# Reordering the tail of the attention phase and the start of the shared FFN: PSUM banks for the second-last chunk's transposes, routing stages, and weight splits on the vector queue

A Trainium2 kernel in raw Bass, reviewed for correctness before it was run.

## The reference

~~~python
import numpy as np
import jax
import jax.numpy as jnp
def _softmax(x, axis=-1):
    return jax.nn.softmax(x, axis=axis)
def _gelu(x):
    return jax.nn.gelu(x, approximate=True)
def _silu(x):
    return jax.nn.silu(x)
def _sigmoid(x):
    return jax.nn.sigmoid(x)
def _layernorm(x, axis=-1, eps=1e-05):
    m = jnp.mean(x, axis=axis, keepdims=True)
    v = jnp.var(x, axis=axis, keepdims=True)
    return (x - m) / jnp.sqrt(v + eps)
def _scatter_add(tgt, idx, src, axis=0):
    return tgt.at[idx].add(src)
def _segment_sum(src, seg, n):
    return jax.ops.segment_sum(src, seg, n)
kernel_name = 'mk_decoder_preln_d1_seqx_r4_1216a4'
def setup_inputs(seed: int=0):
    np.random.seed(seed)
    _w = jnp.asarray
    def _rec_inputs():
        import jax
        import jax.numpy as jnp
        _rk = jax.random.key(seed)
        x = 7.22e-05 + 1 * jax.random.normal(jax.random.fold_in(_rk, 1), (4, 1024, 256), jnp.float32)
        _lenS = 1024 - jax.random.randint(jax.random.fold_in(_rk, 7), (4,), 0, max(1, 1024 // 4) + 1, jnp.int32)
        _lenS2 = 77 - jax.random.randint(jax.random.fold_in(_rk, 8), (4,), 0, max(1, 77 // 4) + 1, jnp.int32)
        _ctx_1024P = jax.random.normal(jax.random.fold_in(_rk, 11), (4, 16, 256), jnp.float32)
        _ctx_1024c = jax.random.dirichlet(jax.random.fold_in(_rk, 511), 0.3 * jnp.ones((16,), jnp.float32), (4, 77))
        _ctx_1024t = jnp.einsum('bsk,bkd->bsd', _ctx_1024c, _ctx_1024P)
        _ctx_1024t = _ctx_1024t * jax.lax.rsqrt(jnp.mean(jnp.square(_ctx_1024t)) + 1e-12) * 0.953939
        ctx_1024 = 4.13588e-05 + 0.999923 * (_ctx_1024t + 0.3 * jax.random.normal(jax.random.fold_in(_rk, 611), (4, 77, 256), jnp.float32))
        return (x, ctx_1024)
    x, ctx_1024 = _rec_inputs()
    def _L0_attn_setup():
        import jax, jax.numpy as jnp
        import numpy as np
        import math
        H = 16
        EPS = 1e-06
        def _apply_kernel(x, orf):
            m, d_k = orf.shape
            proj = jnp.einsum('bhld,md->bhlm', x, orf) / d_k ** 0.25
            norm = jnp.sum(x * x, axis=-1, keepdims=True) / (2.0 * math.sqrt(d_k))
            return (jnp.exp(proj - norm) + EPS) / math.sqrt(m)
        key = jax.random.key(seed)
        ks = jax.random.split(key, 10)
        B, L, D, m = (4, 1024, 256, 64)
        d_k = D // H
        s = 1.0 / math.sqrt(D)
        return {'x': jax.random.normal(ks[0], (B, L, D), jnp.float32), 'Wq': jax.random.normal(ks[1], (D, D), jnp.float32) * s, 'bq': jax.random.normal(ks[2], (D,), jnp.float32) * s, 'Wk': jax.random.normal(ks[3], (D, D), jnp.float32) * s, 'bk': jax.random.normal(ks[4], (D,), jnp.float32) * s, 'Wv': jax.random.normal(ks[5], (D, D), jnp.float32) * s, 'bv': jax.random.normal(ks[6], (D,), jnp.float32) * s, 'Wo': jax.random.normal(ks[7], (D, D), jnp.float32) * s, 'bo': jax.random.normal(ks[8], (D,), jnp.float32) * s, 'orf': jax.random.normal(ks[9], (m, d_k), jnp.float32)}
    _L0_attn_all = _L0_attn_setup()
    _L0_attn_in = {k: v for k, v in _L0_attn_all.items() if k in ('Wq', 'bq', 'Wk', 'bk', 'Wv', 'bv', 'Wo', 'bo', 'orf')}
    del _L0_attn_all
    def _L0_xattn_setup():
        import jax, jax.numpy as jnp
        import numpy as np
        C = 256
        B, SQ, SKV = (4, 512, 512)
        key = jax.random.key(seed)
        ks = jax.random.split(key, 10)
        s = 1.0 / np.sqrt(C)
        return {'x': jax.random.normal(ks[0], (B, SQ, C), jnp.float32), 'content_embeddings': jax.random.normal(ks[1], (B, SKV, C), jnp.float32), 'Wq': jax.random.normal(ks[2], (C, C), jnp.float32) * s, 'bq': jnp.zeros((C,), jnp.float32), 'Wk': jax.random.normal(ks[3], (C, C), jnp.float32) * s, 'bk': jnp.zeros((C,), jnp.float32), 'Wv': jax.random.normal(ks[4], (C, C), jnp.float32) * s, 'bv': jnp.zeros((C,), jnp.float32), 'Wo': jax.random.normal(ks[5], (C, C), jnp.float32) * s, 'bo': jnp.zeros((C,), jnp.float32)}
    _L0_xattn_all = _L0_xattn_setup()
    _L0_xattn_in = {k: v for k, v in _L0_xattn_all.items() if k in ('Wq', 'bq', 'Wk', 'bk', 'Wv', 'bv', 'Wo', 'bo')}
    del _L0_xattn_all
    def _L0_ffn_setup():
        import jax, jax.numpy as jnp
        import numpy as np
        HIDDEN = 256
        MOE_FF = 128
        SHARED_FF = 704
        NUM_EXPERTS = 16
        TOP_K = 2
        NORM_TOPK = True
        key = jax.random.key(seed)
        ks = jax.random.split(key, 8)
        s = 0.02
        return {'layer_input': jax.random.normal(ks[0], (1, 512, HIDDEN), dtype=jnp.float32), 'gate_w': jax.random.normal(ks[1], (NUM_EXPERTS, HIDDEN), dtype=jnp.float32) * s, 'w_gate_up': jax.random.normal(ks[2], (NUM_EXPERTS, HIDDEN, 2 * MOE_FF), dtype=jnp.float32) * s, 'w_down': jax.random.normal(ks[3], (NUM_EXPERTS, MOE_FF, HIDDEN), dtype=jnp.float32) * s, 'shared_w_gate': jax.random.normal(ks[4], (SHARED_FF, HIDDEN), dtype=jnp.float32) * s, 'shared_w_up': jax.random.normal(ks[5], (SHARED_FF, HIDDEN), dtype=jnp.float32) * s, 'shared_w_down': jax.random.normal(ks[6], (HIDDEN, SHARED_FF), dtype=jnp.float32) * s, 'shared_gate_w': jax.random.normal(ks[7], (1, HIDDEN), dtype=jnp.float32) * s}
    _L0_ffn_all = _L0_ffn_setup()
    _L0_ffn_in = {k: v for k, v in _L0_ffn_all.items() if k in ('gate_w', 'w_gate_up', 'w_down', 'shared_w_gate', 'shared_w_up', 'shared_w_down', 'shared_gate_w')}
    del _L0_ffn_all
    return {'x': x, 'ctx_1024': ctx_1024, 'L0_attn_Wq': _L0_attn_in['Wq'], 'L0_attn_bq': _L0_attn_in['bq'], 'L0_attn_Wk': _L0_attn_in['Wk'], 'L0_attn_bk': _L0_attn_in['bk'], 'L0_attn_Wv': _L0_attn_in['Wv'], 'L0_attn_bv': _L0_attn_in['bv'], 'L0_attn_Wo': _L0_attn_in['Wo'], 'L0_attn_bo': _L0_attn_in['bo'], 'L0_attn_orf': _L0_attn_in['orf'], 'L0_xattn_Wq': _L0_xattn_in['Wq'], 'L0_xattn_bq': _L0_xattn_in['bq'], 'L0_xattn_Wk': _L0_xattn_in['Wk'], 'L0_xattn_bk': _L0_xattn_in['bk'], 'L0_xattn_Wv': _L0_xattn_in['Wv'], 'L0_xattn_bv': _L0_xattn_in['bv'], 'L0_xattn_Wo': _L0_xattn_in['Wo'], 'L0_xattn_bo': _L0_xattn_in['bo'], 'L0_ffn_gate_w': _L0_ffn_in['gate_w'], 'L0_ffn_w_gate_up': _L0_ffn_in['w_gate_up'], 'L0_ffn_w_down': _L0_ffn_in['w_down'], 'L0_ffn_shared_w_gate': _L0_ffn_in['shared_w_gate'], 'L0_ffn_shared_w_up': _L0_ffn_in['shared_w_up'], 'L0_ffn_shared_w_down': _L0_ffn_in['shared_w_down'], 'L0_ffn_shared_gate_w': _L0_ffn_in['shared_gate_w']}
def reference(x, ctx_1024, L0_attn_Wq, L0_attn_bq, L0_attn_Wk, L0_attn_bk, L0_attn_Wv, L0_attn_bv, L0_attn_Wo, L0_attn_bo, L0_attn_orf, L0_xattn_Wq, L0_xattn_bq, L0_xattn_Wk, L0_xattn_bk, L0_xattn_Wv, L0_xattn_bv, L0_xattn_Wo, L0_xattn_bo, L0_ffn_gate_w, L0_ffn_w_gate_up, L0_ffn_w_down, L0_ffn_shared_w_gate, L0_ffn_shared_w_up, L0_ffn_shared_w_down, L0_ffn_shared_gate_w):
    import jax
    import jax.numpy as jnp
    def _L0_attn_ref(x, Wq, bq, Wk, bk, Wv, bv, Wo, bo, orf):
        import jax, jax.numpy as jnp
        import numpy as np
        import math
        H = 16
        EPS = 1e-06
        def _apply_kernel(x, orf):
            m, d_k = orf.shape
            proj = jnp.einsum('bhld,md->bhlm', x, orf) / d_k ** 0.25
            norm = jnp.sum(x * x, axis=-1, keepdims=True) / (2.0 * math.sqrt(d_k))
            return (jnp.exp(proj - norm) + EPS) / math.sqrt(m)
        B, L, D = x.shape
        d_k = D // H
        def split(y):
            return y.reshape(B, L, H, d_k).transpose(0, 2, 1, 3)
        q = split(x @ Wq.T + bq)
        k = split(x @ Wk.T + bk)
        v = split(x @ Wv.T + bv)
        q_phi = _apply_kernel(q, orf)
        k_phi = _apply_kernel(k, orf)
        kv = jnp.einsum('bhlm,bhld->bhmd', k_phi, v)
        ksum = jnp.sum(k_phi, axis=2)
        num = jnp.einsum('bhlm,bhmd->bhld', q_phi, kv)
        den = jnp.einsum('bhlm,bhm->bhl', q_phi, ksum)
        out = num / den[..., None]
        out = out.transpose(0, 2, 1, 3).reshape(B, L, D)
        return out @ Wo.T + bo
    def _L0_xattn_ref(x, content_embeddings, Wq, bq, Wk, bk, Wv, bv, Wo, bo):
        import jax, jax.numpy as jnp
        import numpy as np
        C = 256
        B, SQ, SKV = (4, 512, 512)
        queries = x @ Wq.T + bq
        keys = content_embeddings @ Wk.T + bk
        values = content_embeddings @ Wv.T + bv
        scale = 1.0 / jnp.sqrt(jnp.asarray(C, x.dtype))
        scores = jnp.einsum('bqc,bkc->bqk', queries, keys) * scale
        attn = jax.nn.softmax(scores, axis=-1)
        attended = jnp.einsum('bqk,bkc->bqc', attn, values)
        out = x + attended
        return out @ Wo.T + bo
    def _L0_ffn_ref(layer_input, gate_w, w_gate_up, w_down, shared_w_gate, shared_w_up, shared_w_down, shared_gate_w):
        import jax, jax.numpy as jnp
        import numpy as np
        HIDDEN = 256
        MOE_FF = 128
        SHARED_FF = 704
        NUM_EXPERTS = 16
        TOP_K = 2
        NORM_TOPK = True
        B, S, D = layer_input.shape
        x = layer_input.reshape(-1, D)
        N = x.shape[0]
        shared = jax.nn.silu(x @ shared_w_gate.T) * (x @ shared_w_up.T) @ shared_w_down.T
        shared = shared * jax.nn.sigmoid(x @ shared_gate_w.T)
        logits = x @ gate_w.T
        probs = jax.nn.softmax(logits.astype(jnp.float32), axis=-1)
        rw, sel = jax.lax.top_k(probs, TOP_K)
        if NORM_TOPK:
            rw = rw / rw.sum(axis=-1, keepdims=True)
        rw = rw.astype(x.dtype)
        combine = jnp.zeros((N, NUM_EXPERTS), x.dtype).at[jnp.arange(N)[:, None], sel].set(rw)
        gu = jnp.einsum('nd,edf->nef', x, w_gate_up)
        g, h = jnp.split(gu, 2, axis=-1)
        h = jax.nn.silu(g) * h
        expert_out = jnp.einsum('nef,efd,ne->nd', h, w_down, combine)
        out = expert_out + shared
        return out.reshape(B, S, D)
    x = x + _L0_attn_ref(_layernorm(x, axis=-1), L0_attn_Wq, L0_attn_bq, L0_attn_Wk, L0_attn_bk, L0_attn_Wv, L0_attn_bv, L0_attn_Wo, L0_attn_bo, L0_attn_orf)
    x = x + _L0_xattn_ref(_layernorm(x, axis=-1), ctx_1024, L0_xattn_Wq, L0_xattn_bq, L0_xattn_Wk, L0_xattn_bk, L0_xattn_Wv, L0_xattn_bv, L0_xattn_Wo, L0_xattn_bo)
    x = x + _L0_ffn_ref(_layernorm(x, axis=-1), L0_ffn_gate_w, L0_ffn_w_gate_up, L0_ffn_w_down, L0_ffn_shared_w_gate, L0_ffn_shared_w_up, L0_ffn_shared_w_down, L0_ffn_shared_gate_w)
    return x
_drawn_inputs = setup_inputs
def setup_inputs(seed=0):
    import zlib
    import numpy as np
    out = dict(_drawn_inputs(seed))
    spreads = {'L0_xattn_bq': (0.0, 0.55),
     'L0_xattn_bk': (0.0, 0.8),
     'L0_xattn_bv': (0.0, 0.1),
     'L0_xattn_bo': (0.0, 0.1)}
    factors = {'L0_attn_bq': 8.0,
     'L0_attn_bk': 8.0,
     'L0_ffn_gate_w': 8.0,
     'L0_ffn_w_gate_up': 8.0,
     'L0_ffn_w_down': 8.0,
     'L0_ffn_shared_w_gate': 6.174,
     'L0_ffn_shared_w_up': 6.003,
     'L0_ffn_shared_w_down': 6.062,
     'L0_ffn_shared_gate_w': 8.0}
    for name, (base, spread) in spreads.items():
        noise = np.random.default_rng([zlib.crc32(name.encode()), seed]).standard_normal(out[name].shape)
        drawn = base * np.exp(spread * noise) if base else spread * noise
        out[name] = jnp.asarray(drawn.astype(out[name].dtype))
    for name, factor in factors.items():
        out[name] = (out[name] * factor).astype(out[name].dtype)
    return out
~~~

## The kernel before

This version passed the check below.

Parts that the change does not touch are left out, as marked.

~~~python
from contextlib import ExitStack
import concourse.bass as bass
from concourse import mybir
F32 = mybir.dt.float32
F32R = mybir.dt.float32r
I32 = mybir.dt.int32
ALU = mybir.AluOpType
ACT = mybir.ActivationFunctionType
AX_X = mybir.AxisListType.X
P = 128
B, L, D = 4, 1024, 256
H, DK, M = 16, 16, 64
SKV = 77
E, FF, SFF = 16, 128, 704
T = B * L // P
TPC = 4
CH = T // TPC
CT = TPC * P
KD = D // P
HV = H * (DK + 1)
HV2 = 2 * (DK + 1)
PAIRS = H // 2
SF = [P] * (SFF // P) + ([SFF % P] if SFF % P else [])
NF = len(SF)
SW = (NF - 1) * P
assert 2 * SF[-1] == P
CB = 5
CS = 3
ST = (2 * T * P + E * (P - 1)) // P
ST = -(-ST // 8) * 8
EW = KD * 2 * FF + D
KEPS = 1e-6
LN_EPS = 1e-5
NFIRST = 4
NPREP = 2
NLATE = 4
# ... lines 37 to 41 left out
def decoder_layer(nc, x, ctxT, wqT, bq, wkT, bk, wvT, bv, woT, bo, orfT,
                  xwq, xbq, xwkT, xbk, xwvT, xbv, xwoT, xbo,
                  gwT, wgu, wdn, sgT, suT, sdT, ident_d, tri_d, normblk_d, desc16_d, iota_d, out):
    slots_x = nc.dram_tensor("slots_x", (ST * P, D), F32, kind="Internal").ap()
    slots_y = nc.dram_tensor("slots_y", (ST * P, D), F32, kind="Internal").ap()
    with ExitStack() as ctx:
        def sb(name, shape, dt=F32):
            return ctx.enter_context(nc.sbuf_tensor(name, shape, dt))[tuple(slice(None) for _ in shape)]
        def sem(name):
            return ctx.enter_context(nc.semaphore(name))
        def bank(name):
            return ctx.enter_context(nc.psum_tensor(name, [P, 512], F32))
        X = sb("X", [P, T, D])
        XN3 = sb("XN3", [P, T * D])
        GW = sb("GW", [P, KD, E + 1])
        R = sb("R", [P, 4 * M])
        IDENT = sb("IDENT", [P, P])
        TRI = sb("TRI", [P, P])
        ONES = sb("ONES", [P, P])
        EPS = sb("EPS", [P, P])
        BQK = sb("BQK", [P, 2, KD])
        XB = sb("XB", [P, 3, KD])
        BVR = sb("BVR", [P, D])
        BOR = sb("BOR", [P, D])
        XBOR = sb("XBOR", [P, D])
        HALF = sb("HALF", [P, 4])
        DEN = sb("DEN", [P, TPC, H])
        REC = sb("REC", [P, TPC, H])
        SMX = sb("SMX", [P, 3, TPC])
        LOG = sb("LOG", [P, T, E + 1])
        RW = sb("RW", [P, 2, T])
        SIG = sb("SIG", [P, T])
        SLOT = sb("SLOT", [P, 2, T], I32)
        EID = sb("EID", [P, ST], I32)
        SMALL = sb("SMALL", [P, 12, T])
        DESC = sb("DESC", [P, E])
        IOTA = sb("IOTA", [P, ST])
        lnbuf = [[sb(f"ln{n}_{w}", [P, TPC] + s) for w, s in (("st", [6]), ("mv", [2]), ("ve", []), ("rstd", []))]
                 for n in range(3)]
        WQO = sb("WQO", [P, 2, KD, D])
        with ExitStack() as early:
            def eb(name, shape):
                return early.enter_context(nc.sbuf_tensor(name, shape, F32))[tuple(slice(None) for _ in shape)]
            ARENA = eb("ARENA", [P, E * EW])
            XT = eb("XT", [P, KD, T * P])
            SG = eb("SG", [P, KD, SW])
            SU = eb("SU", [P, KD, SW])
            SGU = eb("SGU", [P, KD, P])
            SD = eb("SD", [P, NF, D])
            XWO = eb("XWO", [P, KD, D])
            VP = eb("VP", [P, B, D])
            PROBT = eb("PROBT", [P, CT])
            WKV = eb("WKV", [P, 2, KD, D])
            KVN = eb("KVN", [P, 2, B * HV])
            GK = eb("GK", [P, KD, B * SKV])
            GQ = eb("GQ", [P, B * SKV])
            SOFT = eb("SOFT", [P, 3, TPC * SKV])
# ... lines 99 to 104 left out
        SPLIT = sb("SPLIT", [P, kvn0 + 2 * B * HV + (KD + 1) * B * SKV + 3 * TPC * SKV])
        XS = SPLIT[:, x0:g0].rearrange("p (k n) -> p k n", k=KD)
        GLO = SPLIT[:, g0:u0].rearrange("p (k n) -> p k n", k=KD)
        ULO = SPLIT[:, u0:gu0].rearrange("p (k n) -> p k n", k=KD)
        GULO = SPLIT[:, gu0:d0].rearrange("p (k n) -> p k n", k=KD)
        DLO = SPLIT[:, d0:free0].rearrange("p (f n) -> p f n", f=NF)
        KDT = ARENA[:, 0:4096].rearrange("p (b q n) -> p b q n", b=2, q=4)
        QPHI = ARENA[:, 4096:8192].rearrange("p (i n) -> p i n", i=8)
        XBQ = ARENA[:, 2048:2048 + KD * P].rearrange("p (k n) -> p k n", k=KD)
        X1H, X1L = (SPLIT[:, 9216 + 1024 * i:10240 + 1024 * i].rearrange("p (h n) -> p h n", h=KD) for i in range(2))
        WKVH = SPLIT[:, 11264:12288].rearrange("p (w k n) -> p w k n", w=2, k=KD)
        WKVL = SPLIT[:, wkv0:kvn0].rearrange("p (w k n) -> p w k n", w=2, k=KD)
# ... lines 117 to 119 left out
        XN = ARENA[:, 8192:9216].rearrange("p (j d) -> p j d", j=TPC)
        X2T = ARENA[:, 9216:10240].rearrange("p (h n) -> p h n", h=KD)
        AT = ARENA[:, 10240:11264].rearrange("p (h n) -> p h n", h=KD)
        ATT = ARENA[:, 11264:12288].rearrange("p (j d) -> p j d", j=TPC)
        WEXP = ARENA.rearrange("p (e n) -> p e n", e=E)
        VEXT = XN3[:, 0:8 * HV].rearrange("p (b j n) -> p b j n", b=2, j=TPC)
        KPHI = XN3[:, 2176:4224].rearrange("p (b n) -> p b n", b=2)
        n0 = 4224
        CTXT = XN3[:, n0:n0 + 616].rearrange("p (h n) -> p h n", h=KD)
        KT = XN3[:, n0 + 616:n0 + 1232].rearrange("p (h n) -> p h n", h=KD)
        VT = XN3[:, n0 + 1232:n0 + 1848].rearrange("p (h n) -> p h n", h=KD)
        XWQ, XWK, XWV = (XN3[:, n0 + 1848 + 512 * i:n0 + 2360 + 512 * i].rearrange("p (h n) -> p h n", h=KD)
                         for i in range(3))
        VSUM = XN3[:, 7608:7608 + HV]
        XN3T = XN3[:, :].rearrange("p (t d) -> p t d", t=T)
        ZERO = ARENA[:, 4096:6144]
        KVX = KVN[:, 0, :].rearrange("p (b n) -> p b n", b=B)
        NB = KVN[:, 1, :].rearrange("p (b n) -> p b n", b=B)
        HT = [KVN[:, i // 2, 512 * (i % 2):512 * (i % 2) + 512] for i in range(3)]
        SDIF, PEXP, PROB = (SOFT[:, i, :].rearrange("p (j n) -> p j n", j=TPC) for i in range(3))
        WQ, WO, WK, WV = WQO[:, 0], WQO[:, 1], WKV[:, 0], WKV[:, 1]
        spare = WKV[:, :, :, :].rearrange("p w k n -> p (w k n)")
        KVXB = spare[:, 0:HV]
        GKB = spare[:, 272:272 + KD * 80].rearrange("p (k n) -> p k n", k=KD)
        GQB = spare[:, 432:432 + SKV]
        VPB = spare[:, 512:512 + D]
        SIL = [WQO[:, i].rearrange("p k n -> p (k n)") for i in range(2)]
# ... lines 147 to 152 left out
        HTH = [SPLIT[:, a:a + CT] for a in (h2, kvn0, kvn0 + CT)]
        HTL = [SPLIT[:, h2 + CT:h2 + 2 * CT], XS[:, 0, 0:CT], XS[:, 1, 0:CT]]
        WSPLIT = [p for f in range(NF - 1) for p in ((SG[:, :, f * P:f * P + P], gate_hi[f], GLO[:, :, f * P:f * P + P]),
# ... lines 156 to 158 left out
        NW = 2 * NF - 1
# ... lines 160 to 165 left out
        TMP = [ARENA[:, 4096 + 512 * i:4608 + 512 * i] for i in range(5)]
        CUM = [ARENA[:, 6656 + 768 * i:7424 + 768 * i].rearrange("p (t e) -> p t e", e=E) for i in range(2)]
        GE = ARENA[:, 0:ST * E].rearrange("p (s e) -> p s e", e=E)
        XE = XN3[:, 0:1024].rearrange("p (b d) -> p b d", b=4)
        XET = XN3[:, 1024:1536].rearrange("p (b d) -> p b d", b=2)
        ESIL = XN3[:, 1536:1792].rearrange("p (b d) -> p b d", b=2)
        HE = XN3[:, 1792:2048].rearrange("p (b d) -> p b d", b=2)
        HET = XN3[:, 2048:2304].rearrange("p (b d) -> p b d", b=2)
        YE = XN3[:, 2304:3328].rearrange("p (b d) -> p b d", b=4)
        YG = XN3[:, 4096:8192].rearrange("p (b d) -> p b d", b=16)
# ... lines 176 to 410 left out
        def _(act):
            with nc.allow_non_contiguous_dma(reason="a few hundred bias values"):
                for dst, src in ((IDENT[:, :], ident_d), (BQK[:, 1, :], bk.rearrange("(k p) -> p k", p=P)),
                                 (BVR[:, :], bv[None, :].to_broadcast((P, D))), (BQK[:, 0, :], bq.rearrange("(k p) -> p k", p=P))):
                    act.dma_start(dst, src).then_inc(ld_first, 16)
            def exp_k(c, j, par):
                for half in range(2):
                    n = TPC * c + j
                    act.wait_ge(kf_ps, 2 * n + half + 1)
                    if half == 0:
                        wait(act, kv_ps, n - 1)
                    act.activation(KPHI[:, j % 2, 512 * half:512 * half + 512], pF[half][:, :], ACT.Exp).then_inc(k_exp, 1)
            def square(c, dst, bias, ps, lin, sq, qs=range(4)):
                for q in qs:
                    if q < 2:
                        act.wait_ge(lin, 2 * c + q + 1)
                        act.activation(dst[64:128, q, :], dst[0:64, q, :], ACT.Square).then_inc(sq, 1)
                    else:
                        r = 64 * (q % 2)
                        act.wait_ge(ps, 2 * c + 2)
                        act.activation(dst[0:64, q, :], pK[1][r:r + 64, :], ACT.Identity, bias=bias[r:r + 64, 1:2])
                        act.activation(dst[64:128, q, :], pK[1][r:r + 64, :], ACT.Square, bias=bias[r:r + 64, 1:2]).then_inc(sq, 1)
            def front(c, par):
                act.wait_ge(t1_ps, 2 * c + 1)
                wait(act, xt_save[par], 16 * ((c - par) // 2))
                act.copy(X1T[:, par, 0, :], pT[0][:, :]).then_inc(t1_a, 1)
                for h, s in enumerate((t1_a, t1_d)):
                    act.wait_ge(s, c + 1)
                    act.copy(r32(X1H[:, h, :]), X1T[:, par, h, :]).then_inc(x1_hi, 1)
# ... lines 440 to 458 left out
            body1(1, 0, 1)
            with act.Fori(1, B) as b:
                body1(2 * b, 2 * b - 1, 0)
                body1(2 * b + 1, 2 * b, 1)
            body1(None, CH - 1, 0)
            def exp_q(c, lo, hi):
                for i in range(lo, hi):
                    act.wait_ge(qf_ps, 8 * c + i + 1)
                    act.activation(QPHI[:, i, :], pF[i % 2][:, :], ACT.Exp).then_inc(q_exp, 1)
            def body2(c, d, e):
                if c is not None:
# ... lines 470 to 480 left out
                if e is not None:
                    act.wait_ge(t3_ps, 2 * e + 1)
                    act.wait_ge(xt_save[0], 16 * (B + e))
                    act.copy(X3T[:, 0, :], pF[0][:, :]).then_inc(t3_a, 1)
                if d is not None:
                    act.wait_ge(pt_ps, d + 1)
                    act.copy(PROBT[0:SKV, :], pT[0][0:SKV, :]).then_inc(pt_ev, 1)
                if c is not None:
                    act.wait_ge(at_ps, 2 * c + 1)
                    act.copy(AT[:, 0, :], pT[0][:, :]).then_inc(at_a, 1)
            act.wait_ge(zeroed, 160)
            body2(0, None, None)
            body2(1, 0, None)
            with act.Fori(1, B) as b:
                body2(2 * b, 2 * b - 1, 2 * b - 2)
                body2(2 * b + 1, 2 * b, 2 * b - 1)
            def silu(u, f):
                i = NF * u + f
                act.wait_ge(g_ps, i + 1)
                wait(act, h_rdy, i - 1)
                act.activation(SIL[f % 2][P - SF[f]:P, :], pK[f % 2][0:SF[f], :], ACT.Silu).then_inc(silu_rdy, 1)
            def copy_x3(e, bank):
                act.wait_ge(t3_ps, 2 * e + 1)
                act.wait_ge(xt_save[0], 16 * (B + e))
                act.copy(X3T[:, 0, :], bank[:, :]).then_inc(t3_a, 1)
            d = CH - 1
            copy_x3(d - 1, pF[0])
            silu(0, 0)
            act.wait_ge(t2_ps, 2 * d + 1)
            act.copy(X2T[:, 0, :], pT[0][:, :]).then_inc(t2_a, 1)
            silu(0, 1)
            act.wait_ge(s_dif, d + 1)
            act.activation(PEXP, SDIF, ACT.Exp, scale=float(D) ** -0.5).then_inc(s_exp, 1)
            silu(0, 2)
            act.wait_ge(pt_ps, d + 1)
            act.copy(PROBT[0:SKV, :], pT[0][0:SKV, :]).then_inc(pt_ev, 1)
            silu(0, 3)
            copy_x3(d, pT[0])
            silu(0, 4)
            act.wait_ge(probe_max, 1)
            act.activation(SIG[:, :], LOG[:, :, E], ACT.Exp, scale=-1.0).then_inc(rt_a, 1)
            act.activation(TMP[1], TMP[0], ACT.Exp).then_inc(rt_a, 1)
            silu(0, 5)
            act.wait_ge(o_ps, 2 * CH)
            for f in range(NF):
                silu(1, f)
                for w, w_h, _ in WSPLIT[3 * f:3 * f + 3]:
                    act.copy(r32(w_h), w).then_inc(w_hi, 1)
            def split_x(u):
                act.copy(r32(x_hi(u)), x_whole(u)).then_inc(x_hi_rdy, 1)
            def silu_s(u, f):
                act.wait_ge(h_lo, NF * (u - CS) + f + 1)
                silu(u, f)
            def h_split(u, f):
# ... lines 535 to 544 left out
            silu(2, 1)
            split_x(CS)
            for f in range(2, NF):
                silu(2, f)
            with act.Fori(CS, CB) as u:
                shared_s(u)
            def copy_xt(s, k):
# ... lines 552 to 562 left out
            for s in range(8):
# ... lines 564 to 566 left out
                if s >= 3:
                    copy_y(s - 3, s - 3, (s - 3) // 4)
            with act.Fori(1, ST // 8) as g:
                for k in range(8):
                    copy_xt(8 * g + k, k)
# ... lines 572 to 574 left out
            for s in range(ST - 3, ST):
                copy_y(s, s, s // 4)
            with act.Fori(CB, CH - 1) as u:
                shared_s(u)
            shared_s(CH - 1)
        @block.tensor
        def _(pe):
            def mm(out_, lhsT, rhs, start=True, stop=True, **kw):
                return pe.matmul(out_, lhsT, rhs, start=start, stop=stop, **kw)
            def split_mm(dst, w, x, start, stop):
                for i, (a, b) in enumerate(((w[0], x[0]), (w[1], x[0]), (w[0], x[1]))):
                    last = mm(dst, r32(a), r32(b), start=start and i == 0, stop=stop and i == 2, skip_group_check=True)
                return last
# ... lines 588 to 613 left out
            def k_feat(c, j, par):
                for half in range(2):
# ... lines 616 to 619 left out
                    for q in range(2):
                        last = mm(pF[half][:, 256 * q:256 * q + 256], KDT[:, par, 2 * half + q, j * P:j * P + P], R[:, :])
                    last.then_inc(kf_ps, 1)
            def kv(c, j, par):
# ... lines 624 to 663 left out
            for m in range(KD):
                project(pF[m], XWK, ctx_t, m).then_inc(prep_ps, 1)
            for m in range(KD):
                project(pO[m], XWV, ctx_t, m).then_inc(prep_ps, 1)
# ... lines 668 to 697 left out
            def q_feat(c, lo, hi):
                for i in range(lo, hi):
                    pe.wait_ge(q_sq, 4 * c + i // 2 + 1)
                    if i < 2:
                        wait(pe, (t3_a, t3_d)[i], c - 2)
                    if i >= 2:
                        pe.wait_ge(q_exp, 8 * c + i - 1)
                    mm(pF[i % 2][:, :], R[:, P * (i % 2):P * (i % 2) + P], KDT[:, 0, i // 2, :]).then_inc(qf_ps, 1)
            def num(c, p):
                if p == 0:
# ... lines 708 to 752 left out
            def out_x(c, d):
# ... lines 754 to 762 left out
                for j in range(TPC):
                    last = mm(dst(j), PROBT[0:SKV, j * P:j * P + P], VPB[0:SKV, :], start=False, stop=(j % 2 == 1),
                              skip_group_check=True)
                    if j % 2:
                        last.then_inc(o_ps, 1)
            def t3(c, e, h, bank=pF):
                pe.wait_ge(ln[2][4], TPC * (e + 1))
                if c is not None:
# ... lines 771 to 774 left out
            def router(d):
                pe.wait_ge(t3_a, d + 1)
                pe.wait_ge(t3_d, d + 1)
                pe.wait_ge(r_ev, d + 1)
                for j in range(TPC):
# ... lines 780 to 783 left out
            def body2(c, d, e):
                if c is not None:
                    q_feat(c, 2, 4)
                for p in range(PAIRS):
# ... lines 788 to 795 left out
                    if e is not None and p == PAIRS - 2:
                        t3(c, e, 0)
                if d is not None:
                    prob_t(d)
                if e is not None:
                    t3(c, e, 1)
                if d is not None:
                    out_x(c, d)
# ... lines 804 to 831 left out
            body2(1, 0, None)
            with pe.Fori(1, B - 1) as b:
                body2(2 * b, 2 * b - 1, 2 * b - 2)
                body2(2 * b + 1, 2 * b, 2 * b - 1)
            for c in range(CH - 2, CH):
                body2(c, c - 1, c - 2)
            def gate_up(u, f):
                i = NF * u + f
                wait(pe, h_rdy, i - 1)
                src = [XT[:, k, bass.ds(u * CT, CT)] for k in range(KD)]
                if f == NF - 1:
                    project(pK[f % 2], SGU, src, 0).then_inc(g_ps, 1)
                else:
                    project(pK[f % 2], SG, src, f).then_inc(g_ps, 1)
                    project(pF[f % 2], SU, src, f).then_inc(u_ps, 1)
            def down(u, f):
                i = NF * u + f
# ... lines 849 to 859 left out
            def shared(u):
                gate_up(u, 0)
                for f in range(1, NF):
                    gate_up(u, f)
                    if isinstance(u, int) and u == 1 and f == 4:
                        counts()
                    down(u, f - 1)
                down(u, NF - 1)
            def gate_up_s(u, f):
                pe.wait_ge(h_rdy, NF * u + f - 1)
                xs = [(x_hi(u)[:, k, :], x_lo(u)[:, k, :]) for k in range(KD)]
                if f == NF - 1:
                    sides = ((gu_hi, GULO, pK[f % 2], g_ps),)
                    pe.wait_ge(w_lo, NW)
                else:
                    sides = ((gate_hi[f], GLO[:, :, f * P:f * P + P], pK[f % 2], g_ps), (up_hi[f], ULO[:, :, f * P:f * P + P], pF[f % 2], u_ps))
                    pe.wait_ge(w_lo, 2 * f + 2)
                for w_h, w_l, dst, s in sides:
# ... lines 878 to 880 left out
            def down_s(u, f):
                pe.wait_ge(h_lo, NF * (u - CS) + f + 3)
                pe.wait_ge(w_lo, NW + f + 1)
                if f == 0:
                    pe.wait_ge(s_res, TPC * u)
                for j in range(TPC):
                    hs = [a[0:SF[f], j * P:j * P + P] for a in (HTH[f % 3], HTL[f % 3])]
                    last = split_mm(pO[j // 2][:, D * (j % 2):D * (j % 2) + D], hs, (down_hi[f][0:SF[f], :], DLO[0:SF[f], f, :]),
                                    f == 0 and j % 2 == 0, f == NF - 1 and j % 2 == 1)
                last.then_inc(d_ps, 1)
            def begin_s(u):
                pe.wait_ge(x_lo_rdy, u - CS + 1)
                gate_up_s(u, 0)
            def shared_s(u, more):
                for f in range(1, NF):
                    gate_up_s(u, f)
                    if f >= 2:
                        down_s(u, f - 2)
                if more:
                    begin_s(u + 1)
                down_s(u, NF - 2)
                down_s(u, NF - 1)
            d = CH - 1
            pe.wait_ge(xt_save[0], 16 * (B + d - 1))
            for h in range(KD):
                t3(d, d - 1, h)
            pe.wait_ge(t3_a, d)
            pe.wait_ge(t3_d, d)
            gate_up(0, 0)
            router(d - 1)
            pe.wait_ge(r_ev, d + 1)
            t2(d)
            gate_up(0, 1)
            for j in range(TPC):
                scores(d, j)
            gate_up(0, 2)
            prob_t(d)
            out_x(None, d)
            gate_up(0, 3)
            pe.wait_ge(x2, 2 * d + 2)
            down(0, 0)
            down(0, 1)
            down(0, 2)
            for h in range(KD):
                t3(None, d, h, pT)
            gate_up(0, 4)
            down(0, 3)
            router(d)
            gate_up(0, 5)
            down(0, 4)
            down(0, 5)
            pe.wait_ge(ld_late, 16 * NLATE)
            shared(1)
            pe.wait_ge(xt_save[0], 16 * (B + CH))
            shared(2)
            begin_s(CS)
            for u in range(CS, CB):
                shared_s(u, u < CB - 1)
            pe.wait_ge(ld_exp, 16 * 3)
            pe.wait_ge(s_res, TPC * CB)
            pe.wait_ge(eid_rdy, 1)
            def experts_of(first, n):
# ... lines 943 to 958 left out
            def th(s, k):
                pe.wait_ge(e_h, s + 1)
                wait(pe, e_htev, s - 1)
                pe.transpose(pF[k % 2][:, 0:P], HE[:, k % 2, :], IDENT[:, :]).then_inc(e_ht, 1)
            def dn(s, k, w):
                pe.wait_ge(e_htev, s + 1)
# ... lines 965 to 967 left out
            for s in range(8):
# ... lines 969 to 973 left out
                if s >= 3:
                    dn(s - 3, s - 3, w[s - 3])
            with pe.Fori(1, ST // 8) as g:
                w = experts_of(8 * g - 4, 12)
                for k in range(8):
# ... lines 979 to 989 left out
            pe.wait_ge(e_yev, ST)
            begin_s(CB)
            with pe.Fori(CB, CH - 1) as u:
                shared_s(u, True)
            shared_s(CH - 1, False)
        @block.vector
        def _(dve):
# ... lines 997 to 1015 left out
            def body1(c, d, par):
                if c is not None:
                    dve.wait_ge(t1_ps, 2 * c + 2)
                    wait(dve, xt_save[par], 16 * ((c - par) // 2))
                    dve.tensor_copy(X1T[:, par, 1, :], pT[1][:, :]).then_inc(t1_d, 1)
                    for h, s in enumerate((t1_a, t1_d)):
                        dve.wait_ge(s, c + 1)
                        dve.wait_ge(x1_hi, 2 * c + h + 1)
# ... lines 1024 to 1027 left out
                    if d is not None:
                        wait(dve, kv_ps, TPC * d)
                    more = not (isinstance(c, int) and c == CH - 1)
                    if more:
                        stats(c + 1, 0)
                    for i in range(2):
                        if i == 1 and more:
                            normalize(c + 1, 0, lambda j: XN[:, j, :])
                        dve.wait_ge(v_ps, 2 * c + i + 1)
                        dve.tensor_tensor(
                            VEXT[:, par, 2 * i:2 * i + 2, :].rearrange("p j (h e) -> p j h e", h=H)[:, :, :, 0:DK],
                            pT[i][:, :].rearrange("p (j h e) -> p j h e", j=2, h=H),
                            BVR[:, None, :].to_broadcast((P, 2, D)).rearrange("p j (h e) -> p j h e", h=H),
                            ALU.add).then_inc(v_ev, 1)
                if d is not None and par == 0:
                    dve.wait_ge(kv_ps, TPC * (d + 1))
                    b = (d - 1) // 2
                    state = pO[0][:, 0:HV].rearrange("p (q e) -> p q e", q=PAIRS)
                    kvx = KVX[:, b, :].rearrange("p (q e) -> p q e", q=PAIRS)
                    dve.tensor_copy(kvx[0:64, :, 0:DK + 1], state[0:64, :, 0:DK + 1]).then_inc(kv_ev, 1)
                    dve.tensor_copy(kvx[64:128, :, DK + 1:HV2], state[64:128, :, DK + 1:HV2]).then_inc(kv_ev, 1)
            dve.wait_ge(ld_x[0], 16)
            stats(0, 0)
            normalize(0, 0, lambda j: XN[:, j, :])
            W2 = B * SKV
            dve.wait_ge(wkv_hi, 2)
            for i, w in enumerate((WK, WV)):
                dve.tensor_tensor(r32(WKVL[:, i]), w, WKVH[:, i], ALU.subtract).then_inc(wkv_lo, 1)
            dve.wait_ge(ld_xb, 16 * 3)
            for m in range(KD):
                dve.wait_ge(prep_ps, m + 1)
                dve.tensor_scalar(KT[:, m, :], pF[m][:, 0:W2], XB[:, 1, m:m + 1], None, ALU.add).then_inc(prep_ev, 1)
            for m in range(KD):
                dve.wait_ge(prep_ps, m + 3)
                dve.tensor_scalar(VT[:, m, :], pO[m][:, 0:W2], XB[:, 2, m:m + 1], None, ALU.add).then_inc(prep_ev, 1)
            dve.wait_ge(cleared, 7)
            dve.wait_ge(ld_first, 16 * NFIRST)
            dve.wait_ge(ld_x[1], 16)
            body1(0, None, 0)
            dve.tensor_copy(XBQ, XB[:, 0, :, None].to_broadcast((P, KD, P))).then_inc(xbq_rdy, 1)
            dve.wait_ge(orf_in, 64)
            dve.tensor_scalar(R[0:64, :], R[0:64, :], float(DK) ** -0.25, None, ALU.mult).then_inc(r_ready, 1)
            for m in range(KD):
# ... lines 1071 to 1075 left out
            for b in range(B):
                dve.wait_ge(prep_ps, 8 + (b | 1))
                dve.tensor_tensor(VP[0:SKV, b, :], pF[b // 2][0:SKV, D * (b % 2):D * (b % 2) + D], XBOR[0:SKV, :],
                                  ALU.add).then_inc(prep_ev, 1)
            dve.wait_ge(ld_x[2], 16 * (CH - 2))
            body1(1, 0, 1)
            with dve.Fori(1, B - 1) as b:
                body1(2 * b, 2 * b - 1, 0)
                body1(2 * b + 1, 2 * b, 1)
# ... lines 1085 to 1122 left out
            def body2(c, d, e):
                if d is not None:
                    normalize(d, 1, lambda j: XN[:, j, :])
                    dve.wait_ge(t2_ps, 2 * d + 2)
                    dve.tensor_copy(X2T[:, 1, :], pT[1][:, :]).then_inc(t2_d, 1)
# ... lines 1128 to 1130 left out
                if e is not None:
                    dve.wait_ge(t3_ps, 2 * e + 2)
                    dve.wait_ge(xt_save[0], 16 * (B + e))
                    dve.tensor_copy(X3T[:, 1, :], pF[1][:, :]).then_inc(t3_d, 1)
                if c is not None:
                    divide(c)
# ... lines 1137 to 1154 left out
                if d is not None:
                    dve.wait_ge(xt_save[1], 16 * (B + d))
                    normalize(d, 2, lambda j: XN3C[:, j, :])
                if e is not None:
                    dve.wait_ge(r_ps, e + 1)
# ... lines 1160 to 1172 left out
            for c in range(CH - 2, CH):
                body2(c, c - 1, c - 2)
            def hid(u, f):
                i = NF * u + f
                up = pF[f % 2]
                if f < NF - 1:
                    dve.wait_ge(u_ps, (NF - 1) * u + f + 1)
                else:
                    up = pK[f % 2]
                dve.wait_ge(silu_rdy, i + 1)
                wait(dve, d_ps, i - 2)
                dve.tensor_tensor(HT[f % 3][0:SF[f], :], SIL[f % 2][P - SF[f]:P, :], up[P - SF[f]:P, :], ALU.mult).then_inc(h_rdy, 1)
            def shared_out(u):
                dve.wait_ge(d_ps, NF * u + NF)
                for j in range(TPC):
                    t = TPC * u + j
                    dve.scalar_tensor_tensor(X[:, t, :], pO[j // 2][:, D * (j % 2):D * (j % 2) + D], SIG[:, bass.ds(t, 1)],
                                             X[:, t, :], ALU.mult, ALU.add).then_inc(s_res, 1)
            def w_split(i):
                w, w_h, w_l = WSPLIT[i]
                dve.wait_ge(w_hi, i + 1)
                dve.tensor_tensor(r32(w_l), w, w_h, ALU.subtract).then_inc(w_lo, 1)
            def split_x(u):
                dve.wait_ge(x_hi_rdy, u - CS + 1)
                dve.tensor_tensor(r32(x_lo(u)), x_whole(u), x_hi(u), ALU.subtract).then_inc(x_lo_rdy, 1)
            def hid_s(u, f, between=lambda: None):
                i = NF * u + f
                up = pF[f % 2]
                if f < NF - 1:
                    dve.wait_ge(u_ps, (NF - 1) * u + f + 1)
                else:
                    up = pK[f % 2]
                dve.wait_ge(silu_rdy, i + 1)
# ... lines 1206 to 1208 left out
                dve.wait_ge(d_ps, i - 2)
                dve.wait_ge(h_hi, NF * (u - CS) + f + 1)
                dve.tensor_tensor(r32(HTL[f % 3][0:SF[f], :]), sil[0:SF[f], :], HTH[f % 3][0:SF[f], :], ALU.subtract).then_inc(h_lo, 1)
            steps = [0]
            def step(ins):
# ... lines 1214 to 1226 left out
            def gates_and_probabilities():
# ... lines 1228 to 1232 left out
                step(dve.tensor_tensor(te(2), te(1), over_e(RSUM), ALU.mult))
            def first_choice():
                step(dve.tensor_reduce(M1, te(2), AX_X, ALU.max))
                step(dve.tensor_tensor(te(0), te(2), over_e(M1), ALU.is_equal))
# ... lines 1237 to 1239 left out
                step(dve.scalar_tensor_tensor(te(3), te(1), -4.0, te(2), ALU.mult, ALU.add))
            def second_choice():
                step(dve.tensor_reduce(M2, te(3), AX_X, ALU.max))
                step(dve.tensor_tensor(te(0), te(3), over_e(M2), ALU.is_equal))
# ... lines 1244 to 1246 left out
                dve.tensor_tensor(te(4), te(1), te(2), ALU.add).then_inc(mask_rdy, 1)
            def weights():
                step(dve.tensor_tensor(SUM, M1, M2, ALU.add))
                step(dve.reciprocal(RSUM, SUM))
# ... lines 1251 to 1255 left out
            tot = CUM[1]
            def running_counts():
                dve.wait_ge(rt_ps, 1)
                step(dve.tensor_copy(CUM[0][:, 16:48, :], pT[1][:, :].rearrange("p (t e) -> p t e", e=E)))
# ... lines 1260 to 1262 left out
            end = [TMP[3][:, 64:88], TMP[3][:, 96:120]]
            def first_slots():
                cnt = TMP[3].bitcast(I32)
                step(dve.tensor_scalar(cnt[:, 0:E], tot[:, 47, :], float(P - 1), None, ALU.add))
# ... lines 1267 to 1273 left out
                step(dve.tensor_scalar(TMP[3][:, 144:160], TMP[3][:, 128:144], float(P), None, ALU.mult))
            def slots():
                step(dve.tensor_tensor(te(4), tot[:, 15:47, :], pT[0][:, :].rearrange("p (t e) -> p t e", e=E), ALU.add))
                step(dve.tensor_tensor(te(4), te(4), TMP[3][:, None, 144:160].to_broadcast((P, T, E)), ALU.add))
                for j in range(2):
                    step(dve.tensor_tensor(te(0), te(1 + j), te(4), ALU.mult))
                    step(dve.tensor_reduce(SMALL[:, 7 + j, :], te(0), AX_X, ALU.add))
                step(dve.tensor_copy(SLOT[:, 0, :], SMALL[:, 7, :]))
                dve.tensor_copy(SLOT[:, 1, :], SMALL[:, 8, :]).then_inc(slots_rdy, 1)
            def tile_experts():
                ends = end[0][:, None, 8:24].to_broadcast((P, ST, E))
                step(dve.tensor_tensor(GE, IOTA[:, :, None].to_broadcast((P, ST, E)), ends, ALU.is_ge))
                step(dve.tensor_reduce(TMP[0][:, 0:ST], GE, AX_X, ALU.add))
                dve.tensor_scalar(EID[:, :], TMP[0][:, 0:ST], float(E - 1), float(EW), ALU.min, ALU.mult).then_inc(eid_rdy, 1)
            def copy_x3(e, bank):
                dve.wait_ge(t3_ps, 2 * e + 2)
                dve.wait_ge(xt_save[0], 16 * (B + e))
                dve.tensor_copy(X3T[:, 1, :], bank[:, :]).then_inc(t3_d, 1)
            def logits(e):
                dve.wait_ge(r_ps, e + 1)
                dve.tensor_copy(LOG[:, TPC * e:TPC * e + TPC, :], pR[:, :, 0:E + 1]).then_inc(r_ev, 1)
            d = CH - 1
            copy_x3(d - 1, pF[1])
            normalize(d, 1, lambda j: XN[:, j, :])
            logits(d - 1)
            hid(0, 0)
            dve.wait_ge(t2_ps, 2 * d + 2)
            dve.tensor_copy(X2T[:, 1, :], pT[1][:, :]).then_inc(t2_d, 1)
            hid(0, 1)
            softmax(d)
            hid(0, 2)
            residual(d, o_ps, x2)
            dve.wait_ge(x2, 2 * d + 2)
            stats(d, 2)
            dve.wait_ge(xt_save[1], 16 * (B + d))
            normalize(d, 2, lambda j: XN3C[:, j, :])
            hid(0, 3)
            copy_x3(d, pT[1])
            hid(0, 4)
            dve.wait_ge(ld_late, 16 * NLATE)
            logits(d)
            less_max()
            hid(0, 5)
            gates_and_probabilities()
            shared_out(0)
            for f, stage in enumerate((first_choice, second_choice, weights, running_counts, first_slots, slots)):
                hid(1, f)
                stage()
            shared_out(1)
            hid(2, 0)
            tile_experts()
            w_split(0)
            w_split(1)
            for f in range(1, NF):
                hid(2, f)
                for i in range(2 * f, min(2 * f + 2, NW)):
                    w_split(i)
                if f == 2:
                    split_x(CS)
            shared_out(2)
            for i in range(NW, NW + NF):
                w_split(i)
            dve.sem_inc(h_lo, 2)
            with dve.Fori(CS, CB) as u:
                for f in range(NF):
                    hid_s(u, f)
                    if f == 2:
                        split_x(u + 1)
                shared_out(u)
            def hidden(s, k):
                dve.wait_ge(e_silu, s + 1)
                wait(dve, e_ht, s - 1)
                dve.tensor_tensor(HE[:, k % 2, :], ESIL[:, k % 2, :], pK[k % 2][:, FF:2 * FF], ALU.mult).then_inc(e_h, 1)
            def copy_ht(s, k):
                dve.wait_ge(e_ht, s + 1)
                wait(dve, e_dn, s - 1)
                dve.tensor_copy(HET[:, k % 2, :], pF[k % 2][:, 0:P]).then_inc(e_htev, 1)
            hidden(0, 0)
            for s in range(1, 8):
                hidden(s, s)
                copy_ht(s - 1, s - 1)
            with dve.Fori(1, ST // 8) as g:
                for k in range(8):
                    hidden(8 * g + k, k)
                    copy_ht(8 * g + k - 1, k - 1)
            copy_ht(ST - 1, ST - 1)
            def combine(t):
                for j in range(2):
# ... lines 1362 to 1365 left out
                    dve.scalar_tensor_tensor(X[:, t, :], YG[:, k, :], RW[:, j, t:t + 1], X[:, t, :],
                                             ALU.mult, ALU.add).then_inc(comb if j else comb1, 1)
            dve.wait_ge(s_res, TPC * CB)
            tiles = 0
            for u in range(CB, CH):
                for f in range(NF):
                    first = tiles
                    pair = 0 if (u, f) == (CB, 0) else min(2, T - tiles)
                    hid_s(u, f, (lambda t=first: combine(t)) if pair else (lambda: None))
                    if pair == 2:
                        combine(first + 1)
# ... lines 1377 to 1382 left out
_OUTS = [((B, L, D), "float32")]
def kernel(**inputs):
    import numpy as np
    import concourse.bacc as bacc
    from concourse import mybir as mb
    from concourse.bass_utils import run_bass_kernel_spmd
    g = {k: np.asarray(v) for k, v in inputs.items()}
    t = lambda a: np.ascontiguousarray(a.T)
    arrays = {
        "x": g["x"].reshape(B * L, D), "ctxT": t(g["ctx_1024"].reshape(B * SKV, D)),
# ... lines 1393 to 1406 left out
    args = [nc.dram_tensor(k, v.shape, mb.dt.from_np(v.dtype), kind="ExternalInput").ap() for k, v in arrays.items()]
    shape, dtype = _OUTS[0]
    o = nc.dram_tensor("out_0", (B * L, D), mb.dt.from_np(np.dtype(dtype)), kind="ExternalOutput").ap()
# ... lines 1410 to 1413 left out
~~~

## The change

The change aims to remove stalls where the attention pipeline drains into the shared FFN. The transposes of chunk `d - 1` go to the `pT` banks instead of `pF`, so `gate_up(0, 0)` and `gate_up(0, 1)` can start without waiting for the copies out of `pF`. On the vector engine, `slots` and `tile_experts` move behind `hid(2, 0)` and `hid(2, 1)`. The six down-weight splits become filler inside `hid_s` for `u == CS`, and the two starting credits of `h_lo` are given at the top of the stream.

~~~diff
--- before.py
+++ after.py
@@ -503,9 +503,9 @@
                 act.wait_ge(t3_ps, 2 * e + 1)
                 act.wait_ge(xt_save[0], 16 * (B + e))
                 act.copy(X3T[:, 0, :], bank[:, :]).then_inc(t3_a, 1)
             d = CH - 1
-            copy_x3(d - 1, pF[0])
+            copy_x3(d - 1, pT[0])
             silu(0, 0)
             act.wait_ge(t2_ps, 2 * d + 1)
             act.copy(X2T[:, 0, :], pT[0][:, :]).then_inc(t2_a, 1)
             silu(0, 1)
@@ -902,16 +902,14 @@
                 down_s(u, NF - 1)
             d = CH - 1
             pe.wait_ge(xt_save[0], 16 * (B + d - 1))
             for h in range(KD):
-                t3(d, d - 1, h)
-            pe.wait_ge(t3_a, d)
-            pe.wait_ge(t3_d, d)
+                t3(d, d - 1, h, pT)
             gate_up(0, 0)
             router(d - 1)
+            gate_up(0, 1)
             pe.wait_ge(r_ev, d + 1)
             t2(d)
-            gate_up(0, 1)
             for j in range(TPC):
                 scores(d, j)
             gate_up(0, 2)
             prob_t(d)
@@ -1045,8 +1043,9 @@
                     state = pO[0][:, 0:HV].rearrange("p (q e) -> p q e", q=PAIRS)
                     kvx = KVX[:, b, :].rearrange("p (q e) -> p q e", q=PAIRS)
                     dve.tensor_copy(kvx[0:64, :, 0:DK + 1], state[0:64, :, 0:DK + 1]).then_inc(kv_ev, 1)
                     dve.tensor_copy(kvx[64:128, :, DK + 1:HV2], state[64:128, :, DK + 1:HV2]).then_inc(kv_ev, 1)
+            dve.sem_inc(h_lo, 2)
             dve.wait_ge(ld_x[0], 16)
             stats(0, 0)
             normalize(0, 0, lambda j: XN[:, j, :])
             W2 = B * SKV
@@ -1292,9 +1291,9 @@
             def logits(e):
                 dve.wait_ge(r_ps, e + 1)
                 dve.tensor_copy(LOG[:, TPC * e:TPC * e + TPC, :], pR[:, :, 0:E + 1]).then_inc(r_ev, 1)
             d = CH - 1
-            copy_x3(d - 1, pF[1])
+            copy_x3(d - 1, pT[1])
             normalize(d, 1, lambda j: XN[:, j, :])
             logits(d - 1)
             hid(0, 0)
             dve.wait_ge(t2_ps, 2 * d + 2)
@@ -1315,29 +1314,25 @@
             less_max()
             hid(0, 5)
             gates_and_probabilities()
             shared_out(0)
-            for f, stage in enumerate((first_choice, second_choice, weights, running_counts, first_slots, slots)):
+            for f, stage in enumerate((first_choice, second_choice, weights, running_counts, first_slots)):
                 hid(1, f)
                 stage()
+            hid(1, 5)
             shared_out(1)
-            hid(2, 0)
-            tile_experts()
-            w_split(0)
-            w_split(1)
-            for f in range(1, NF):
+            for f in range(NF):
                 hid(2, f)
+                if f < 2:
+                    (slots, tile_experts)[f]()
                 for i in range(2 * f, min(2 * f + 2, NW)):
                     w_split(i)
                 if f == 2:
                     split_x(CS)
             shared_out(2)
-            for i in range(NW, NW + NF):
-                w_split(i)
-            dve.sem_inc(h_lo, 2)
-            with dve.Fori(CS, CB) as u:
+            for u in range(CS, CB):
                 for f in range(NF):
-                    hid_s(u, f)
+                    hid_s(u, f, (lambda i=NW + f: w_split(i)) if u == CS else (lambda: None))
                     if f == 2:
                         split_x(u + 1)
                 shared_out(u)
             def hidden(s, k):
~~~

## The check

The check is the build for the chip, then a run in the instruction-level simulator with its race detector on. The run must end, and the outputs must be finite and agree with the reference within bounds. The ways it can end:

A. it passes
B. a data race: two accesses to the same memory (SBUF, PSUM or DRAM) that nothing orders, a PSUM bank conflict among them
C. a semaphore race: a wait that different increments can meet, or an increment or clear that is not ordered with a wait and can change what the wait sees
D. deadlock or hang: instructions wait on each other for ever, whether the build finds the cycle, the simulator stops, or the run times out
E. NaN or inf turns up in an output or on the way
F. wrong values: finite, but they differ from the reference by more than the check allows
G. a read of memory that was never written or still holds another tile's data, or an access out of bounds
H. the build refuses the kernel: no space, an operand or instruction that the hardware rules do not allow, or a check of the builder such as low-precision accumulation
I. the chip stops the program with an error

## The review, before the run

Constants: CH = 8, d = 7, NF = 6, NW = 11, CS = 3, CB = 5.

**`pT` in the tail (riskiest).**
- `t3(d, d - 1, h, pT)` now makes the first PE writes to `pT` after the last `body2(7, 6, 5)`.
- The AT copies out of `pT` should be finished, because the output projection needs AT.
- The second possible reader is the logits copy from `pR`. `pR` must alias a bank, since `pT`, `pF`, `pK` and `pO` are already all eight.
- The old tail narrows where `pR` can be:
  - `router(d)` runs while `down` accumulates over all of `pO`, so not `pO`.
  - It follows `gate_up(0, 4)`, whose `pK[0]` and `pF[0]` are still unread, so neither of those.
  - `gate_up(0, 5)` then overwrites `pK[1]` with no `r_ev` wait, so not `pK[1]`.
  - That leaves `pT` or `pF[1]`.
- `pe.wait_ge(r_ev, d + 1)` directly before `t2(d)` points to `pT`.

If `pR` is in `pT`, the reader at risk is the logits copy of chunk 5.
- In the vector `body2` it comes after `normalize(d, 2, ...)`, behind `dve.wait_ge(r_ps, e + 1)`.
- The visible waits before the new transposes are `xt_save[0]` and `ln[2][4] >= TPC * (e + 1)` = 28. The second is met by normalize of chunk 6, just ahead of that logits copy.
- Neither covers the copy. The first wait that does is inside `router(d - 1)`: `r_ev >= 7`, or `t3_d >= 7`. It comes after the transposes.
- The old code wrote `pF` here and first touched `pT` in `router`, behind those waits.
- The Trainium skill's PSUM page says a TensorE write and a VectorE read on the same bank and quadrant collide whichever columns they touch.
- It is safe only if an omitted wait on PE covers that copy. The late place of the logits copy in the vector order makes that unlikely.

If `pR` is `pF[1]`, `gate_up(0, 1)` now overwrites it before `pe.wait_ge(r_ev, d + 1)`. That is also a race.

**Removed `t3_a`/`t3_d` waits.** `router(d - 1)` waits for both at 7 before `t2(d)` reuses `pT`. `pF` is free once `q_exp` is complete and the copies of chunk 5's X3T out of it are done, which `xt_save[0]` at 160 covers. `pK` should be free once `divide(7)` has fed the attention transposes. No cycle: ACT and DVE copy X3T first, then `router`, then logits, then `t2`.

**SIL and HT reuse.** `silu(0, 1)` overwrites WO only after `g_ps >= 2`, which follows the output projection on PE. `hid(0, 0)` follows `num` in the same way. Safe.

**`h_lo`.** The total is unchanged. `silu_s(3, 0)` now passes at once, but `silu` still needs `h_rdy >= 17` and `g_ps >= 19`. Those cover the `SIL[0]` reader `hid(2, 4)` and all PE work of `shared(2)`. `down_s(3, 0)` waits for 3, which is two credits plus the first real increment. Safe.

**`w_lo`.** Splits 0 to 10 keep their order and 11 to 16 follow. `down_s(3, f)` waits for `NW + f + 1`, given in `hid_s(3, f)` before its `h_lo` increment. `hid_s(3, 3)` needs `d_ps >= 19`, that is `down_s(3, 0)`, which needs `w_lo >= 12`, already given. No deadlock. The down splits still come after `shared_out(2)`, so the plain `down(2, f)` reads of SD are finished.

**Routing stages.** The order first_slots, slots, tile_experts is kept, and `step` counts still match. `pT[0]` stays intact until the experts, which wait for `eid_rdy`. The omitted DMA gates are assumed to use `slots_rdy` and `eid_rdy`.

**Loop.** `range(CS, CB)` unrolls the same two trips, and the `lambda i=NW + f` default binds correctly. Numerics and shapes do not change.

The place deserving least trust is `t3(d, d - 1, h, pT)` against the previous logits read.

Chances: A 36%, B 52%, C 2%, D 4%, E 1%, F 2%, G 1%, H 1%, I 1%.

Forecast: B

## The result

The version failed with a data race.

~~~text
PsumBankConflict: PSUM bank conflict (core 0): PE WRITE(pT0) and the earlier DVE READ(pT0) both use PSUM bank 0, partitions 0-31, and nothing orders them: the earlier instruction is DVE instruction #551 and engine PE is only synchronized with DVE instructions through #550. Two engines may not access one 2048-byte PSUM bank within the same 32-partition quadrant at the same time, reads included and whether or not their bytes overlap (here partitions 0-127 on DVE and 0-127 on PE): the bank is one single-ported RAM per partition and the hardware does not arbitrate. On trn2 the NEFF runs to completion and NRT reports TRAINIUM_NC_ERROR_TYPE_PSUM_COLLISION (NRT_EXEC_COMPLETED_WITH_ERR, code 1004), a colliding read can return corrupted data and a colliding Activation or DVE write is mostly dropped; measured for every pairing of a PE write, an Activation read or write and a DVE read or write in one block, clean across quadrants and across banks. Order the two with a semaphore wait, or put them on different banks. (neuron-cc's scheduler fences such pairs, in a pass concourse does not run; Tile serializes the accesses to each PSUM bank.)
Prior Instruction I-6278 : DVE TensorCopy wait:S[r_ps]>=6 out=[dt.float32@LOG_set+340:[[544, 128], [1, 68]]] in=[dt.float32@pT0_set:[[512, 128], [32, 4], [1, 17]]]  update:S[r_ev]++1
Current Instruction I-3632 :  PE Matmult wait:S[q_exp]>=63 out=[dt.float32@pT0_set:[[512, 128], [1, 128]]] in=[dt.float32@IDENT_set:[[128, 128], [1, 128]], dt.float32@ARENA_set+2048:[[12288, 128], [1, 128]]] start_tensor_calc=True stop_tensor_calc=True is_transpose=True tile_size=(128, 128) tile_position=(0, 0) 
~~~

## The repair

A later version passed the same check. Against the failing version:

~~~diff
--- before.py
+++ after.py
@@ -895,24 +895,25 @@
                 for f in range(1, NF):
                     gate_up_s(u, f)
                     if f >= 2:
                         down_s(u, f - 2)
                 if more:
                     begin_s(u + 1)
                 down_s(u, NF - 2)
                 down_s(u, NF - 1)
             d = CH - 1
-            pe.wait_ge(xt_save[0], 16 * (B + d - 1))
+            pe.wait_ge(xt_save[0], 16 * (B + 1))
+            gate_up(0, 0)
+            pe.wait_ge(r_ev, d)
             for h in range(KD):
                 t3(d, d - 1, h, pT)
-            gate_up(0, 0)
+            gate_up(0, 1)
             router(d - 1)
-            gate_up(0, 1)
             pe.wait_ge(r_ev, d + 1)
             t2(d)
             for j in range(TPC):
                 scores(d, j)
             gate_up(0, 2)
             prob_t(d)
             out_x(None, d)
             gate_up(0, 3)
             pe.wait_ge(x2, 2 * d + 2)
~~~

## Why

**The two accesses.** The earlier one is the logits copy of chunk 5.
- It writes `LOG_set+340`. `LOG` has `E + 1` = 17 values per tile, so 340 / 17 = 20 = `TPC * 5`.
- Its wait, `r_ps` at 6, is `dve.wait_ge(r_ps, e + 1)` with e = 5. That places it in the last vector call, `body2(7, 6, 5)`.
- Its source is `pT0`, four runs of 17 at a step of 32. So `pR` is a view of the bank `pT[0]`.

The later one is a PE transpose into `pT0`. It fits the first transpose of `t3(d, d - 1, h, pT)` with h = 0 and d = 7, which is the first PE work on `pT` after `body2(7, 6, 5)`. The lines inside `t3` that would name its input and its `q_exp` wait are left out.

**Why nothing orders them.** The printed waits before that transpose are these.
- `pe.wait_ge(xt_save[0], 16 * (B + d - 1))` is 160. It is met once chunk 5's X3T is saved. The copies into that X3T come before the logits copy in the vector order, and no printed line makes the save wait for the logits copy.
- `pe.wait_ge(ln[2][4], TPC * (e + 1))` is 28, met by the normalize of chunk 6. In the vector `body2` that normalize stands directly before `dve.wait_ge(r_ps, e + 1)` and the copy. This fits the tool's account that PE is synchronized through #550 and the copy is #551.
- The attached `q_exp` wait of 63 counts ScalarE's exponentials out of `pF`. It guards the bank used before, not the new one.

The copy announces itself through `r_ev`. PE next waits on that in `router(d - 1)`, after the transposes.

The version before passed because its tail wrote these transposes to `pF`. Its first write to `pT` came in `router(d - 1)`, behind `t3_d` at 7. The vector engine gives that increment only after chunk 5's logits copy.

**The count.** `router(d)` waits for `r_ev` at `d + 1`. Already `router(0)` needs 1 before any logits copy can run, so some left-out line must give a starting credit. With a credit of one, the copy of chunk e leaves `r_ev` at e + 2, and chunk 5's leaves it at 7.

**The repair.** The curing line is `pe.wait_ge(r_ev, d)`, placed before the `t3` loop. It waits for 7, the value that chunk 5's copy supplies. It asks for no more than that: 8 would need chunk 6's logits, whose router comes later on PE. This is a true order on the reader's own increment, so it cures the race and does not merely quiet the checker.

The other repair lines are not the cure.
- Moving `gate_up(0, 0)` ahead of the transposes gives PE work during the wait, but shows no wait on the copy.
- Lowering the `xt_save[0]` wait to `16 * (B + 1)` fits that move: it covers the save of chunk 0, whose columns `gate_up(0, 0)` reads. The copies into X3T keep their own waits.
- Moving `gate_up(0, 1)` before `router(d - 1)` is scheduling.

The repair does not touch the reordered routing stages, the `w_split` filler, the early `h_lo` credits or the unrolled loop, so they had no part in this failure.

Not settled: where the credit of `r_ev` is given, and whether the added wait alone would pass without the moves (not run).

## On a chip

Yes, it can do harm on a chip if the two accesses meet, or if the transpose lands first, since its 128 columns cover the logits still to be read. The Trainium skill's PSUM page says that a TensorE write and a VectorE read on one bank and quadrant are not arbitrated: the run ends with status 1004 and the read can return wrong data. Here that data would be router logits. No chip run of this kernel is shown.

## The review in hindsight

The review forecast the right letter and named the two accesses that the tool later reported. The deciding step was to work out where `pR` lives although its definition is left out. By seeing which banks were still live around `router(d)`, it narrowed the choice to `pT` or `pF[1]`, and `pe.wait_ge(r_ev, d + 1)` before `t2(d)` pointed to `pT`.

It then set the `ln[2][4]` wait of 28 against the vector order and saw that the logits copy comes just after the normalize that meets it. The tool's #550 and #551 agree.

It left 36% on a pass because a left-out wait might have ordered the pair. That doubt was fair: the printed lines could not exclude it. One small gap: it quoted `r_ev >= 7` as covering the copy without counting the starting credit that makes 7 the value after chunk 5.

## What to carry to other kernels

When a write moves to another PSUM bank, list every earlier access to the new bank by another engine, including views under other names, and find the wait that covers the last of them on each engine. The waits already in the routine may protect only the old bank.

A wait on an engine's semaphore covers that engine's instructions at most up to the one that increments, so a read issued just after that one is still unordered. On PSUM, different columns of one bank do not help: order by bank and quadrant.
